# Expert-phase Pool start-up: zeroing of the `hl` padding and of the gather ring, and the order of Pool's memsets, gathers and scatter-adds

A Trainium2 kernel in raw Bass, reviewed for correctness before it was run.

## The reference

~~~python
import numpy as np
import jax
import jax.numpy as jnp
def _softmax(x, axis=-1):
    return jax.nn.softmax(x, axis=axis)
def _gelu(x):
    return jax.nn.gelu(x, approximate=True)
def _silu(x):
    return jax.nn.silu(x)
def _sigmoid(x):
    return jax.nn.sigmoid(x)
def _layernorm(x, axis=-1, eps=1e-05):
    m = jnp.mean(x, axis=axis, keepdims=True)
    v = jnp.var(x, axis=axis, keepdims=True)
    return (x - m) / jnp.sqrt(v + eps)
def _scatter_add(tgt, idx, src, axis=0):
    return tgt.at[idx].add(src)
def _segment_sum(src, seg, n):
    return jax.ops.segment_sum(src, seg, n)
kernel_name = 'mk_decoder_preln_d1_seqx_r4_aaf2dd'
def setup_inputs(seed: int=0):
    np.random.seed(seed)
    _w = jnp.asarray
    def _rec_inputs():
        import jax
        import jax.numpy as jnp
        _rk = jax.random.key(seed)
        x = -0.0003929 + 0.9999 * jax.random.normal(jax.random.fold_in(_rk, 1), (4, 512, 512), jnp.float32)
        _lenS = 512 - jax.random.randint(jax.random.fold_in(_rk, 7), (4,), 0, max(1, 512 // 4) + 1, jnp.int32)
        _lenS2 = 512 - jax.random.randint(jax.random.fold_in(_rk, 8), (4,), 0, max(1, 512 // 4) + 1, jnp.int32)
        _ctx_2048P = jax.random.normal(jax.random.fold_in(_rk, 11), (4, 16, 512), jnp.float32)
        _ctx_2048c = jax.random.dirichlet(jax.random.fold_in(_rk, 511), 0.3 * jnp.ones((16,), jnp.float32), (4, 512))
        _ctx_2048t = jnp.einsum('bsk,bkd->bsd', _ctx_2048c, _ctx_2048P)
        _ctx_2048t = _ctx_2048t * jax.lax.rsqrt(jnp.mean(jnp.square(_ctx_2048t)) + 1e-12) * 0.953939
        ctx_2048 = -0.000514642 + 1.00011 * (_ctx_2048t + 0.3 * jax.random.normal(jax.random.fold_in(_rk, 611), (4, 512, 512), jnp.float32))
        return (x, ctx_2048)
    x, ctx_2048 = _rec_inputs()
    def _L0_attn_setup():
        import jax, jax.numpy as jnp
        import numpy as np
        EMBED_DIM = 512
        NUM_HEADS = 16
        HEAD_DIM = EMBED_DIM // NUM_HEADS
        WINDOW = 128
        THETA = 10000.0
        def _rope_cos_sin(seq_len, dim, dtype):
            inv_freq = 1.0 / THETA ** (jnp.arange(0, dim, 2, dtype=jnp.float32) / dim)
            t = jnp.arange(seq_len, dtype=jnp.float32)
            angles = t[:, None] * inv_freq[None, :]
            angles = jnp.repeat(angles, 2, axis=-1)
            return (jnp.cos(angles).astype(dtype), jnp.sin(angles).astype(dtype))
        def _rotate_half(x):
            x2 = x.reshape(*x.shape[:-1], x.shape[-1] // 2, 2)
            rot = jnp.stack([-x2[..., 1], x2[..., 0]], axis=-1)
            return rot.reshape(x.shape)
        key = jax.random.key(seed)
        k1, k2, k3, k4 = jax.random.split(key, 4)
        x = jax.random.normal(k1, (2, 512, EMBED_DIM), dtype=jnp.float32)
        scale = 1.0 / np.sqrt(EMBED_DIM)
        W_qkv = jax.random.normal(k2, (EMBED_DIM, 3 * EMBED_DIM), dtype=jnp.float32) * scale
        W_out = jax.random.normal(k3, (EMBED_DIM, EMBED_DIM), dtype=jnp.float32) * scale
        b_out = jax.random.normal(k4, (EMBED_DIM,), dtype=jnp.float32) * 0.01
        return {'x': x, 'W_qkv': W_qkv, 'W_out': W_out, 'b_out': b_out}
    _L0_attn_all = _L0_attn_setup()
    _L0_attn_in = {k: v for k, v in _L0_attn_all.items() if k in ('W_qkv', 'W_out', 'b_out')}
    del _L0_attn_all
    def _L0_xattn_setup():
        import jax, jax.numpy as jnp
        import numpy as np
        DIM = 512
        NHEADS = 32
        HEAD_DIM = DIM // NHEADS
        EPS = 1e-06
        def _rmsnorm(t):
            return t * jax.lax.rsqrt(jnp.mean(t * t, axis=-1, keepdims=True) + EPS)
        key = jax.random.key(seed)
        kx, kc, kq, kk, kv = jax.random.split(key, 5)
        x = jax.random.normal(kx, (2, 1024, DIM), dtype=jnp.float32)
        context = jax.random.normal(kc, (2, 128, DIM), dtype=jnp.float32)
        std = 0.02
        Wq = jax.random.normal(kq, (DIM, DIM), dtype=jnp.float32) * std
        Wk = jax.random.normal(kk, (DIM, DIM), dtype=jnp.float32) * std
        Wv = jax.random.normal(kv, (DIM, DIM), dtype=jnp.float32) * std
        return {'x': x, 'context': context, 'Wq': Wq, 'Wk': Wk, 'Wv': Wv}
    _L0_xattn_all = _L0_xattn_setup()
    _L0_xattn_in = {k: v for k, v in _L0_xattn_all.items() if k in ('Wq', 'Wk', 'Wv')}
    del _L0_xattn_all
    def _L0_ffn_setup():
        import jax, jax.numpy as jnp
        import numpy as np
        B, S, D = (2, 512, 512)
        E, I, TOPK = (64, 192, 8)
        M = B * S
        CAP = 2 * (M * TOPK) // E
        def _moe(x, router_weight, gate_proj, up_proj, down_proj):
            b, s, d = x.shape
            xf = x.reshape(-1, d)
            m = xf.shape[0]
            logits = xf @ router_weight
            probs = jax.nn.softmax(logits.astype(jnp.float32), axis=-1)
            topw, topi = jax.lax.top_k(probs, TOPK)
            topw = topw / topw.sum(axis=-1, keepdims=True)
            flat_e = topi.reshape(-1)
            flat_w = topw.reshape(-1).astype(x.dtype)
            order = jnp.argsort(flat_e)
            se = flat_e[order]
            tok = order // TOPK
            counts = jax.ops.segment_sum(jnp.ones_like(flat_e), flat_e, num_segments=E)
            starts = jnp.cumsum(counts) - counts
            pos = jnp.arange(m * TOPK) - starts[se]
            valid = pos < CAP
            posc = jnp.minimum(pos, CAP - 1)
            xe = jnp.zeros((E, CAP, d), x.dtype).at[se, pos].set(xf[tok], mode='drop')
            h = jax.nn.silu(jnp.einsum('ecd,edi->eci', xe, gate_proj)) * jnp.einsum('ecd,edi->eci', xe, up_proj)
            ye = jnp.einsum('eci,eid->ecd', h, down_proj)
            contrib = jnp.where(valid[:, None], ye[se, posc], 0.0) * flat_w[order][:, None]
            out = jnp.zeros((m, d), x.dtype).at[tok].add(contrib)
            return out.reshape(b, s, d)
        key = jax.random.key(seed)
        k0, k1, k2, k3, k4 = jax.random.split(key, 5)
        return {'x': jax.random.normal(k0, (B, S, D), jnp.float32), 'router_weight': jax.random.normal(k1, (D, E), jnp.float32) * 0.02, 'gate_proj': jax.random.normal(k2, (E, D, I), jnp.float32) * 0.02, 'up_proj': jax.random.normal(k3, (E, D, I), jnp.float32) * 0.02, 'down_proj': jax.random.normal(k4, (E, I, D), jnp.float32) * 0.02}
    _L0_ffn_all = _L0_ffn_setup()
    _L0_ffn_in = {k: v for k, v in _L0_ffn_all.items() if k in ('router_weight', 'gate_proj', 'up_proj', 'down_proj')}
    del _L0_ffn_all
    return {'x': x, 'ctx_2048': ctx_2048, 'L0_attn_W_qkv': _L0_attn_in['W_qkv'], 'L0_attn_W_out': _L0_attn_in['W_out'], 'L0_attn_b_out': _L0_attn_in['b_out'], 'L0_xattn_Wq': _L0_xattn_in['Wq'], 'L0_xattn_Wk': _L0_xattn_in['Wk'], 'L0_xattn_Wv': _L0_xattn_in['Wv'], 'L0_ffn_router_weight': _L0_ffn_in['router_weight'], 'L0_ffn_gate_proj': _L0_ffn_in['gate_proj'], 'L0_ffn_up_proj': _L0_ffn_in['up_proj'], 'L0_ffn_down_proj': _L0_ffn_in['down_proj']}
def reference(x, ctx_2048, L0_attn_W_qkv, L0_attn_W_out, L0_attn_b_out, L0_xattn_Wq, L0_xattn_Wk, L0_xattn_Wv, L0_ffn_router_weight, L0_ffn_gate_proj, L0_ffn_up_proj, L0_ffn_down_proj):
    import jax
    import jax.numpy as jnp
    def _L0_attn_ref(x, W_qkv, W_out, b_out):
        import jax, jax.numpy as jnp
        import numpy as np
        EMBED_DIM = 512
        NUM_HEADS = 16
        HEAD_DIM = EMBED_DIM // NUM_HEADS
        WINDOW = 128
        THETA = 10000.0
        def _rope_cos_sin(seq_len, dim, dtype):
            inv_freq = 1.0 / THETA ** (jnp.arange(0, dim, 2, dtype=jnp.float32) / dim)
            t = jnp.arange(seq_len, dtype=jnp.float32)
            angles = t[:, None] * inv_freq[None, :]
            angles = jnp.repeat(angles, 2, axis=-1)
            return (jnp.cos(angles).astype(dtype), jnp.sin(angles).astype(dtype))
        def _rotate_half(x):
            x2 = x.reshape(*x.shape[:-1], x.shape[-1] // 2, 2)
            rot = jnp.stack([-x2[..., 1], x2[..., 0]], axis=-1)
            return rot.reshape(x.shape)
        b, l, e = x.shape
        qkv = jnp.einsum('ble,ef->blf', x, W_qkv)
        qkv = qkv.reshape(b, l, NUM_HEADS, HEAD_DIM, 3)
        qkv = jnp.moveaxis(qkv, (4, 2), (0, 2))
        q, k, v = (qkv[0], qkv[1], qkv[2])
        cos, sin = _rope_cos_sin(l, HEAD_DIM, x.dtype)
        q = q * cos + _rotate_half(q) * sin
        k = k * cos + _rotate_half(k) * sin
        i = jnp.arange(l)[:, None]
        j = jnp.arange(l)[None, :]
        mask = (j <= i) & (j >= i - WINDOW)
        scale = 1.0 / np.sqrt(HEAD_DIM)
        scores = jnp.einsum('bhid,bhjd->bhij', q, k) * scale
        scores = jnp.where(mask, scores, jnp.finfo(scores.dtype).min)
        attn = jax.nn.softmax(scores, axis=-1)
        out = jnp.einsum('bhij,bhjd->bhid', attn, v)
        out = jnp.moveaxis(out, 1, 2).reshape(b, l, e)
        return jnp.einsum('ble,ef->blf', out, W_out) + b_out
    def _L0_xattn_ref(x, context, Wq, Wk, Wv):
        import jax, jax.numpy as jnp
        import numpy as np
        DIM = 512
        NHEADS = 32
        HEAD_DIM = DIM // NHEADS
        EPS = 1e-06
        def _rmsnorm(t):
            return t * jax.lax.rsqrt(jnp.mean(t * t, axis=-1, keepdims=True) + EPS)
        b, n, _ = x.shape
        m = context.shape[1]
        q = x @ Wq.T
        k_raw = context @ Wk.T
        v_raw = context @ Wv.T
        q = q.reshape(b, n, NHEADS, HEAD_DIM).transpose(0, 2, 1, 3)
        kv = jnp.concatenate([k_raw, v_raw], axis=-1)
        kv = kv.reshape(b, m, NHEADS, HEAD_DIM, 2)
        k = kv[..., 0].transpose(0, 2, 1, 3)
        v = kv[..., 1].transpose(0, 2, 1, 3)
        q = _rmsnorm(q)
        k = _rmsnorm(k)
        scale = HEAD_DIM ** (-0.5)
        scores = jnp.einsum('bhnd,bhmd->bhnm', q, k) * scale
        attn = jax.nn.softmax(scores, axis=-1)
        out = jnp.einsum('bhnm,bhmd->bhnd', attn, v)
        return out.transpose(0, 2, 1, 3).reshape(b, n, NHEADS * HEAD_DIM)
    def _L0_ffn_ref(x, router_weight, gate_proj, up_proj, down_proj):
        import jax, jax.numpy as jnp
        import numpy as np
        B, S, D = (2, 512, 512)
        E, I, TOPK = (64, 192, 8)
        M = B * S
        CAP = 2 * (M * TOPK) // E
        def _moe(x, router_weight, gate_proj, up_proj, down_proj):
            b, s, d = x.shape
            xf = x.reshape(-1, d)
            m = xf.shape[0]
            logits = xf @ router_weight
            probs = jax.nn.softmax(logits.astype(jnp.float32), axis=-1)
            topw, topi = jax.lax.top_k(probs, TOPK)
            topw = topw / topw.sum(axis=-1, keepdims=True)
            flat_e = topi.reshape(-1)
            flat_w = topw.reshape(-1).astype(x.dtype)
            order = jnp.argsort(flat_e)
            se = flat_e[order]
            tok = order // TOPK
            counts = jax.ops.segment_sum(jnp.ones_like(flat_e), flat_e, num_segments=E)
            starts = jnp.cumsum(counts) - counts
            pos = jnp.arange(m * TOPK) - starts[se]
            valid = pos < CAP
            posc = jnp.minimum(pos, CAP - 1)
            xe = jnp.zeros((E, CAP, d), x.dtype).at[se, pos].set(xf[tok], mode='drop')
            h = jax.nn.silu(jnp.einsum('ecd,edi->eci', xe, gate_proj)) * jnp.einsum('ecd,edi->eci', xe, up_proj)
            ye = jnp.einsum('eci,eid->ecd', h, down_proj)
            contrib = jnp.where(valid[:, None], ye[se, posc], 0.0) * flat_w[order][:, None]
            out = jnp.zeros((m, d), x.dtype).at[tok].add(contrib)
            return out.reshape(b, s, d)
        return _moe(x, router_weight, gate_proj, up_proj, down_proj)
    x = x + _L0_attn_ref(_layernorm(x, axis=-1), L0_attn_W_qkv, L0_attn_W_out, L0_attn_b_out)
    x = x + _L0_xattn_ref(_layernorm(x, axis=-1), ctx_2048, L0_xattn_Wq, L0_xattn_Wk, L0_xattn_Wv)
    x = x + _L0_ffn_ref(_layernorm(x, axis=-1), L0_ffn_router_weight, L0_ffn_gate_proj, L0_ffn_up_proj, L0_ffn_down_proj)
    return x
_drawn_inputs = setup_inputs
def setup_inputs(seed=0):
    import zlib
    import numpy as np
    out = dict(_drawn_inputs(seed))
    spreads = {}
    factors = {'L0_attn_b_out': 6.238,
     'L0_ffn_router_weight': 6.001,
     'L0_ffn_gate_proj': 5.774,
     'L0_ffn_up_proj': 5.661,
     'L0_ffn_down_proj': 5.655}
    for name, (base, spread) in spreads.items():
        noise = np.random.default_rng([zlib.crc32(name.encode()), seed]).standard_normal(out[name].shape)
        drawn = base * np.exp(spread * noise) if base else spread * noise
        out[name] = jnp.asarray(drawn.astype(out[name].dtype))
    for name, factor in factors.items():
        out[name] = (out[name] * factor).astype(out[name].dtype)
    return out
~~~

## The kernel before

This version failed with a data race:

~~~text
RaceCondition: Serialization hazard (Pool instruction with Q7 core 0 writing SBUF partitions 64-79 then Pool instruction with Q7 core 4 writing SBUF partitions 64-79): the earlier instruction is Pool instruction #177 and engine Pool is only synchronized with Pool instructions through #176 when the current instruction issues; two Q7 cores both reading, or both writing, the same 16 SBUF partitions at the same time can corrupt data and hang the Pool engine (seen on trn2 hardware). Make the Pool engine wait for the earlier instruction's completion before it issues the current one.
Earlier instruction:
I-9052 :  PL Memset out=[dt.float32@ex_hl_set+65792:[[1024, 64], [512, 2], [1, 256]]] mode=Const constant=0  update:S[ex_zero]++1
Current instruction:
I-9053 :  PL Memset out=[dt.float32@ex_xg_set:[[4608, 128], [1, 1152]]] mode=Const constant=0  update:S[ex_empty]++1
~~~

Parts that the change does not touch are left out, as marked.

~~~python
from contextlib import ExitStack
import concourse.bass as bass
from concourse import mybir
F32 = mybir.dt.float32
F32R = mybir.dt.float32r
BF16 = mybir.dt.bfloat16
I32 = mybir.dt.int32
U32 = mybir.dt.uint32
ALU = mybir.AluOpType
ACT = mybir.ActivationFunctionType
AX = mybir.AxisListType
P = 128
B, S, D = 4, 512, 512
T = S // P
NT = B * T
C = D // P
H1, D1 = 16, 32
H2, D2 = 32, 16
E, I, TOPK = 64, 192, 8
CAP = 256
CT = CAP // P
XW = D + E
LN_EPS, RMS_EPS = 1e-5, 1e-6
MASKED = -1e30
START = 2
K_IDENT, K_TRI, K_MASK, K_ROPE = 0, 128, 256, 256 + 3 * 256
K_IOTA = K_ROPE + 4 * T * D1
K_TOK = K_IOTA + P
K_COLS = K_TOK + NT
class Phase:
    def __init__(self, nc, ctx, tag):
        self.nc, self.ctx, self.tag, self.sems = nc, ctx, tag, []
    def sb(self, name, shape, dt=F32):
        return self.ctx.enter_context(self.nc.sbuf_tensor(f"{self.tag}_{name}", shape, dt))
    def ps(self, name, shape, dt=F32):
        return self.ctx.enter_context(self.nc.psum_tensor(f"{self.tag}_{name}", shape, dt))
    def sem(self, name):
        self.sems.append(self.ctx.enter_context(self.nc.semaphore(f"{self.tag}_{name}")))
# ... lines 39 to 513 left out
def cross_attention(nc, ident, stage, w_w, context, w_router, x1, x2, xn3, logits):
    W2 = 4 * D2
    PAIRS = H2 // 2
    G = H2 // 4
    with ExitStack() as ctx:
# ... lines 519 to 609 left out
        KQ = 2 * T
# ... lines 611 to 614 left out
        UNITS = G * T * 2
        PER_SLOT = [len(range(i, UNITS, 3)) for i in range(3)]
        def reads(engine, upto):
            return sum(u % 2 == engine for u in range(upto))
        READS = reads(0, 4 * KQ)
# ... lines 620 to 890 left out
        def _(pe):
# ... lines 892 to 991 left out
            def middle(b):
# ... lines 993 to 1004 left out
                WORK = G * T
# ... lines 1006 to 1015 left out
class ExpertWeights:
    AHEAD = 4
# ... lines 1018 to 1035 left out
def route(nc, consts, logits, target, xn3, weights_of, odd_sum):
    NONE = E * CAP
    with ExitStack() as ctx:
# ... lines 1039 to 1068 left out
        zero = m.sb("zero", [P, D])
        s_zero, st_zero = m.sem("zeroed"), m.sem("st_zero")
        pos = m.ps("pos", [P, 2, NT // 2, E])
        count = m.ps("count", [P, 2, NT // 2, E])
# ... lines 1073 to 1077 left out
        CUT = NT * 11 // 16
# ... lines 1079 to 1087 left out
        def _(sp):
            sp.dma_start(k_sb[:], consts).then_inc(ld, 16)
            for e in range(weights_of.AHEAD):
                weights_of.load_gate_up(sp, e, e)
                weights_of.load_down(sp, e, e)
            sp.wait_ge(s_zero, 1)
            sp.dma_start(odd_sum.rearrange("(n p) d -> p n d", p=P),
                         zero[:].unsqueeze(1).to_broadcast([P, NT, D])).then_inc(st_zero, 16)
# ... lines 1096 to 1100 left out
        def _(pool):
            pool.memset(nothing[:].bitcast(F32), 0.0).then_inc(s_c, 1)
            pool.memset(zero[:], 0.0).then_inc(s_zero, 1)
            pool.wait_ge(s_place, 1)
            pool.tensor_tensor(picked[:, CUT:], onehot[:, CUT:],
                               place[:, CUT:].unsqueeze(2).to_broadcast([P, NT - CUT, TOPK, E]), ALU.mult).then_inc(s_picked, 1)
        @block.scalar
        def _(act):
            act.wait_ge(s_top, 1)
            act.activation(diff[:], diff[:], ACT.Exp).then_inc(s_exp, 1)
            act.activation(gates[:], gates[:], ACT.Exp).then_inc(s_exp, 1)
            act.wait_ge(s_c, 2)
            with act.Fori(0, NT // 2) as r:
                for i in range(2):
                    n = 2 * r + i
                    act.wait_ge(s_col, START + n + 1)
                    act.wait_ge(s_add, START + n - 1)
                    act.activation(column_id[:, i], is_column[:, i], ACT.Copy,
                                   scale=token1[:, bass.ds(n, 1)]).then_inc(s_id, 1)
        @block.tensor
        def _(pe):
            for out, matrix, done in ((count, ones, s_count), (pos, tri, s_pos)):
                for i in range(2):
                    pe.wait_ge(s_onehot, 1 + i)
                    for k in range(TOPK):
                        last = pe.matmul(out[:, i], matrix[:], onehot[:, i * NT // 2:(i + 1) * NT // 2, k, :],
                                         start=(k == 0), stop=(k == TOPK - 1))
                    last.then_inc(done, 1)
            pe.wait_ge(s_c, 1)
            pe.matmul(table[:], nothing[:, 0], nothing[:, 0], start=True, stop=False)
            with pe.Fori(0, NT // 2) as r:
                for i in range(2):
                    pe.wait_ge(s_id, START + 2 * r + i + 1)
                    pe.wait_ge(s_row, START + 2 * r + i + 1)
                    for k in range(TOPK):
                        last = pe.matmul(table[:], is_row[:, i, k], column_id[:, i, k], start=False, stop=False)
                    last.then_inc(s_add, 1)
            pe.matmul(table[:], nothing[:, 0], nothing[:, 0], start=False, stop=True).then_inc(s_table, 1)
        @block.vector
        def _(dve):
            steps = [0]
            def then(ins):
                steps[0] += 1
                ins.then_inc(s_d, 1)
                dve.wait_ge(s_d, steps[0])
            for n in range(NT):
                last = dve.max(top[:, n], logits[:, n])
            then(last)
            for n in range(NT):
                last = dve.max_index(index[:, n], top[:, n], logits[:, n])
            then(last)
            dve.tensor_tensor(gates[:], logits[:], top[:, :, 0:1].to_broadcast([P, NT, E]), ALU.subtract)
            dve.tensor_tensor(diff[:], top[:], top[:, :, 0:1].to_broadcast([P, NT, TOPK]), ALU.subtract).then_inc(s_top, 1)
            then(dve.tensor_copy(indexf[:], index[:]))
            dve.wait_ge(ld, 16)
            dve.wait_ge(s_c, 1)
            dve.tensor_scalar(token1[:], k_sb[:, K_TOK:K_TOK + NT], 1.0, None, ALU.add).then_inc(s_c, 1)
            dve.tensor_scalar(spare[:], k_sb[:, K_TOK:K_TOK + CT], float(NT * P + 1), None, ALU.add)
            dve.tensor_copy(tri[:], k_sb[:, K_TRI:K_TRI + P])
            dve.memset(ones[:], 1.0)
            dve.tensor_scalar(first[:, 0], iota, float(CAP), None, ALU.mult)
            then(dve.tensor_scalar(full[:], iota, float(CAP), float(CAP), ALU.mult, ALU.add))
            for i in range(2):
                half = slice(i * NT // 2, (i + 1) * NT // 2)
                dve.tensor_tensor(onehot[:, half].rearrange("p n k e -> p (n k) e"),
                                  indexf[:, half].rearrange("p n k -> p (n k)").unsqueeze(2)
                                  .to_broadcast([P, NT // 2 * TOPK, E]),
                                  iota.unsqueeze(1).to_broadcast([P, NT // 2 * TOPK, E]), ALU.is_equal).then_inc(s_onehot, 1)
            for n in range(1, NT):
                if (n - 1) % (NT // 2) == 0:
                    dve.wait_ge(s_count, 1 + (n - 1) // (NT // 2))
                then(dve.tensor_tensor(first[:, n], first[:, n - 1], count[:, (n - 1) // (NT // 2), (n - 1) % (NT // 2)],
                                       ALU.add))
            dve.wait_ge(s_pos, 2)
            then(dve.tensor_tensor(place[:], pos[:].rearrange("p a n e -> p (a n) e"), first[:], ALU.add))
            then(dve.tensor_tensor(over[:], place[:], full[:].unsqueeze(1).to_broadcast([P, NT, E]), ALU.is_ge))
            then(dve.tensor_scalar(over[:], over[:], float(2 * NONE), None, ALU.mult))
            dve.tensor_tensor(place[:], place[:], over[:], ALU.add).then_inc(s_place, 1)
            dve.wait_ge(s_place, 1)
            then(dve.tensor_tensor(picked[:, 0:CUT], onehot[:, 0:CUT],
                                   place[:, 0:CUT].unsqueeze(2).to_broadcast([P, CUT, TOPK, E]), ALU.mult))
            dve.wait_ge(s_picked, 1)
            then(dve.tensor_reduce(slotf[:], picked[:], AX.X, ALU.add))
            then(dve.tensor_scalar(slotf[:], slotf[:], float(NONE), None, ALU.min))
            then(dve.tensor_scalar(row[:], indexf[:], -float(CAP), None, ALU.mult))
            then(dve.tensor_tensor(row[:], row[:], slotf[:], ALU.add))
            then(dve.tensor_scalar(upper[:], row[:], float(P), None, ALU.is_ge))
            dve.tensor_scalar(column[:], indexf[:], float(CT), None, ALU.mult)
            then(dve.tensor_scalar(less[:], upper[:], -float(P), None, ALU.mult))
            dve.tensor_tensor(row[:], row[:], less[:], ALU.add)
            then(dve.tensor_tensor(column[:], column[:], upper[:], ALU.add))
            with dve.Fori(0, NT // 2) as r:
                for i in range(2):
                    n = 2 * r + i
                    dve.wait_ge(s_add, START + n - 1)
                    dve.tensor_tensor(is_column[:, i], numbers, column[:, bass.ds(n, 1)].rearrange("p a k -> p (a k)")
                                      .unsqueeze(2).to_broadcast([P, TOPK, P]), ALU.is_equal).then_inc(s_col, 1)
                    dve.tensor_tensor(is_row[:, i], numbers, row[:, bass.ds(n, 1)].rearrange("p a k -> p (a k)")
                                      .unsqueeze(2).to_broadcast([P, TOPK, P]), ALU.is_equal).then_inc(s_row, 1)
            dve.wait_ge(s_exp, 2)
            then(dve.tensor_reduce(total[:], diff[:], AX.X, ALU.add))
            then(dve.reciprocal(total[:], total[:]))
            dve.tensor_tensor(gates[:], gates[:], total[:].unsqueeze(2).to_broadcast([P, NT, E]),
                              ALU.mult).then_inc(s_gates, 1)
            dve.wait_ge(s_table, 1)
            then(dve.tensor_copy(held[:].rearrange("p e j -> p (e j)"), table[:]))
            then(dve.tensor_scalar(empty[:], held[:], 0.0, None, ALU.is_equal))
            then(dve.tensor_tensor(empty[:], empty[:], spare[:].unsqueeze(1).to_broadcast([P, E, CT]), ALU.mult))
            then(dve.scalar_tensor_tensor(targetf[:], held[:], -1.0, empty[:], ALU.add, ALU.add))
            dve.tensor_copy(target[:], targetf[:].rearrange("p e j -> p (e j)")).then_inc(s_slot, 1)
            dve.wait_ge(s_slot, 1)
def experts(nc, ident, target, xn3, weights_of, odd_sum, out):
    R = I - P
    RING, DL = weights_of.AHEAD, 2
    PIECES = 4
    out_pieces, odd_pieces = [a.rearrange("(i n) d -> i n d", i=PIECES) for a in (out, odd_sum)]
    with ExitStack() as ctx:
        m = Phase(nc, ctx, "ex")
        raw, rawd, ld_w, ld_d = weights_of.raw, weights_of.rawd, weights_of.ld_w, weights_of.ld_d
        wh = m.sb("wh", [P, 2, C, 3, P], F32R)
        wl = m.sb("wl", [P, 2, C, 3, P], F32R)
        dh = m.sb("dh", [P, 2, 2, D], F32R)
        dl = m.sb("dl", [P, 2, D], F32R)
        xg = m.sb("xg", [P, RING, CT, XW])
        xh = m.sb("xh", [P, 2, C, CAP], F32R)
        xl = m.sb("xl", [P, 2, C, CAP], F32R)
        sg = m.sb("sg", [P, 2, 2, CAP])
        h = m.sb("h", [P, 2, 2, CAP])
        hh = m.sb("hh", [P, 2, 2, CAP], F32R)
        hl = m.sb("hl", [P, 2, 2, CAP], F32R)
        y = m.sb("y", [P, RING, CT, D])
        bx = [m.ps(f"bx{i}", [P, C, P]) for i in range(2)]
        ba = [m.ps(f"ba{i}", [P, 2, CAP]) for i in range(2)]
        bb = [m.ps(f"bb{i}", [P, CAP]) for i in range(2)]
        by = [m.ps(f"by{i}", [P, D]) for i in range(2)]
        ld_g = [m.sem(f"ld_g{k}") for k in range(RING)]
        st_y = [m.sem(f"st_y{k}") for k in range(RING)]
        st_out, s_zero, s_empty = m.sem("st_out"), m.sem("zero"), m.sem("empty")
        counters = []
        def counter(name):
            counters.append(m.sem(name))
            return counters[-1]
        s_wh, s_wl, s_dh, s_dl, s_xT, s_xh, s_xl, s_gu = [counter(n) for n in "wh wl dh dl xT xh xl gu".split()]
        s_sg, s_h, s_hh, s_hl, s_dn, s_yA, s_yD = [counter(n) for n in "sg h hh hl dn yA yD".split()]
        with nc.Block() as block:
            @block.sync
            def _(sp):
                for c in counters:
                    sp.sem_inc(c, START)
        def wait(eng, sem, count):
            if not isinstance(count, int) or count > 0:
                eng.wait_ge(sem, START + count)
        ROUNDS = (E - RING - 1) // RING
        def loop(eng, first, step, last):
            first()
            for e in range(RING + 1):
                step(e, e % RING, e // RING)
            with eng.Fori(1, ROUNDS) as r:
                for k in range(1, RING + 1):
                    step(RING * r + k, k % RING, r + k // RING)
            for e in range(RING * ROUNDS + 1, E):
                step(e, e % RING, e // RING)
            last()
        def gate_of(e):
            return slice(D + e, D + e + 1) if isinstance(e, int) else bass.ds(e + D, 1)
        block = m.main_block()
        @block.sync
        def _(sp):
            def step(e, k, r):
                if not isinstance(e, int) or e < E - RING:
                    wait(sp, s_wl, 2 * e + 2)
                    weights_of.load_gate_up(sp, e + RING, k)
                    wait(sp, s_dl, DL * e + DL)
                    weights_of.load_down(sp, e + RING, k)
            loop(sp, lambda: None, step, lambda: None)
        @block.gpsimd
        def _(pool):
            def gather(e):
                if e >= RING:
                    pool.wait_ge(s_yA, START + e - RING + 1)
                    pool.wait_ge(s_yD, START + e - RING + 1)
                for j in range(CT):
                    at = CT * e + j
                    pool.indirect_dma_start(out=xg[:, e % RING, j, :], out_offset=None, in_=xn3,
                                            in_offset=bass.IndirectOffsetOnAxis(target[:, at:at + 1], 0),
                                            bounds_check=NT * P - 1, oob_is_err=False).then_inc(ld_g[e % RING], 16)
            def add(e):
                pool.wait_ge(s_yA, START + e + 1)
                pool.wait_ge(s_yD, START + e + 1)
                if e > 1:
                    pool.wait_ge(st_y[(e - 2) % RING], 16 * CT * ((e - 2) // RING + 1))
                for j in range(CT):
                    at = CT * e + j
                    pool.indirect_dma_start(out=odd_sum if e % 2 else out, out_offset=bass.IndirectOffsetOnAxis(target[:, at:at + 1], 0),
                                            in_=y[:, e % RING, j, :], in_offset=None, bounds_check=NT * P - 1,
                                            oob_is_err=False, compute_op=ALU.add)\
                        .then_inc(st_y[e % RING], 16)
            pool.memset(hl[R:2 * R, :, 1].bitcast(F32), 0.0).then_inc(s_zero, 1)
            def empty(k):
                pool.memset(xg[:, k], 0.0).then_inc(s_empty, 1)
            for e in range(2):
                empty(e)
                pool.wait_ge(s_empty, e + 1)
                gather(e)
            for e in range(E):
                if e + 2 < RING:
                    empty(e + 2)
                    pool.wait_ge(s_empty, e + 3)
                if e + 2 < E:
                    gather(e + 2)
                if e >= 2:
                    add(e - 2)
            add(E - 2)
            add(E - 1)
            for k in range(RING):
                pool.wait_ge(st_y[k], 16 * CT * E // RING)
            for i in range(PIECES):
                pool.dma_start(out_pieces[i], odd_pieces[i], accum_op=ALU.add, max_dma_last_dim=8192).then_inc(st_out, 16)
            pool.wait_ge(st_out, 16 * PIECES)
        def weight_parts(i, k):
            both = raw[:, k].rearrange("p n c f -> p c n f")
            yield both[:, :, :, 0:P], wh[:, i, :, 0:2, :], wl[:, i, :, 0:2, :]
            yield both[:, :, :, P:I], *(w[:, i, :, 2, :].rearrange("p c (n f) -> p c n f", n=2) for w in (wh, wl))
        @block.scalar
        def _(act):
            def weights(e, i, k, r):
                act.wait_ge(ld_w[k], 32 * (r + 1))
                wait(act, s_gu, e - 1)
                for src, hi, _ in weight_parts(i, k):
                    act.activation(hi, src, ACT.Copy).then_inc(s_wh, 1)
            def down_weights(e, i, k, r):
                act.wait_ge(ld_d[k], 32 * (r + 1))
                wait(act, s_dn, 2 * e - 2)
                act.activation(dh[:, i, 0], rawd[:, k, 0], ACT.Copy).then_inc(s_dh, 1)
                act.activation(dh[0:R, i, 1], rawd[0:R, k, 1], ACT.Copy).then_inc(s_dh, 1)
            def tokens(e, i):
                for j in range(CT):
                    act.wait_ge(s_xT, START + CT * e + j + 1)
                    act.activation(xh[:, i, :, j * P:(j + 1) * P], bx[j][:], ACT.Copy).then_inc(s_xh, 1)
            def inner(e, i):
                act.wait_ge(s_gu, START + e + 1)
                act.activation(sg[:, i, 0], ba[i][:, 0], ACT.Silu).then_inc(s_sg, 1)
                act.activation(sg[0:R, i, 1], bb[i][0:R], ACT.Silu).then_inc(s_sg, 1)
            def inner_high(e, i):
                act.wait_ge(s_h, START + 2 * e + 2)
                act.activation(hh[:, i, 0], h[:, i, 0], ACT.Copy).then_inc(s_hh, 1)
                act.activation(hh[0:R, i, 1], h[0:R, i, 1], ACT.Copy).then_inc(s_hh, 1)
                act.activation(hh[R:2 * R, i, 1], h[0:R, i, 1], ACT.Copy).then_inc(s_hh, 1)
            def store(e, k, r):
                act.wait_ge(s_dn, START + 2 * e + 1)
                if not isinstance(e, int) or e >= RING:
                    act.wait_ge(st_y[k], 16 * CT * r)
                act.activation(y[:, k, 0], by[0][:], ACT.Copy,
                               scale=xg[:, k, 0, gate_of(e)]).then_inc(s_yA, 1)
            def first():
                weights(0, 0, 0, 0)
                down_weights(0, 0, 0, 0)
                tokens(0, 0)
            def step(e, k, r):
                ahead = not isinstance(e, int) or e < E - 1
                i, turn = k % 2, ((k + 1) % RING, r + (k + 1) // RING)
                if ahead:
                    weights(e + 1, 1 - i, *turn)
                inner(e, i)
                if ahead:
                    tokens(e + 1, 1 - i)
                inner_high(e, i)
                if not isinstance(e, int) or e > 0:
                    store(e - 1, (k - 1) % RING, r - (k == 0))
                if ahead:
                    down_weights(e + 1, 1 - i, *turn)
            loop(act, first, step, lambda: store(E - 1, (E - 1) % RING, (E - 1) // RING))
        @block.vector
        def _(dve):
            def weights(e, i, k):
                dve.wait_ge(s_wh, START + 2 * e + 2)
                for src, hi, lo in weight_parts(i, k):
                    dve.tensor_tensor(lo, src, hi.bitcast(F32), ALU.subtract).then_inc(s_wl, 1)
            def down_weights(e, i, k):
                dve.wait_ge(s_dh, START + 2 * e + 1)
                dve.tensor_tensor(dl[:, i], rawd[:, k, 0], dh[:, i, 0].bitcast(F32), ALU.subtract).then_inc(s_dl, 1)
                dve.wait_ge(s_dh, START + 2 * e + 2)
                dve.tensor_tensor(dh[R:2 * R, i, 1], rawd[0:R, k, 1], dh[0:R, i, 1].bitcast(F32),
                                  ALU.subtract).then_inc(s_dl, 1)
            def tokens(e, i):
                for j in range(CT):
                    dve.wait_ge(s_xh, START + CT * e + j + 1)
                    at = slice(j * P, (j + 1) * P)
                    dve.tensor_tensor(xl[:, i, :, at], bx[j][:], xh[:, i, :, at].bitcast(F32), ALU.subtract).then_inc(s_xl, 1)
            def inner(e, i):
                dve.wait_ge(s_sg, START + 2 * e + 2)
                dve.tensor_tensor(h[:, i, 0], ba[i][:, 1], sg[:, i, 0], ALU.mult).then_inc(s_h, 1)
                dve.tensor_tensor(h[0:R, i, 1], bb[i][R:2 * R], sg[0:R, i, 1], ALU.mult).then_inc(s_h, 1)
            def inner_low(e, i):
                dve.wait_ge(s_hh, START + 3 * e + 2)
                dve.tensor_tensor(hl[:, i, 0], h[:, i, 0], hh[:, i, 0].bitcast(F32), ALU.subtract).then_inc(s_hl, 1)
                dve.tensor_tensor(hl[0:R, i, 1], h[0:R, i, 1], hh[0:R, i, 1].bitcast(F32), ALU.subtract).then_inc(s_hl, 1)
            def store(e, k, r):
                dve.wait_ge(s_dn, START + 2 * e + 2)
                if not isinstance(e, int) or e >= RING:
                    dve.wait_ge(st_y[k], 16 * CT * r)
                dve.tensor_scalar(y[:, k, 1], by[1][:], xg[:, k, 1, gate_of(e)], None, ALU.mult).then_inc(s_yD, 1)
            def first():
                weights(0, 0, 0)
                tokens(0, 0)
                down_weights(0, 0, 0)
            def step(e, k, r):
                ahead = not isinstance(e, int) or e < E - 1
                i = k % 2
                if ahead:
                    weights(e + 1, 1 - i, (k + 1) % RING)
                inner(e, i)
                if ahead:
                    tokens(e + 1, 1 - i)
                inner_low(e, i)
                if not isinstance(e, int) or e > 0:
                    store(e - 1, (k - 1) % RING, r - (k == 0))
                if ahead:
                    down_weights(e + 1, 1 - i, (k + 1) % RING)
            loop(dve, first, step, lambda: store(E - 1, (E - 1) % RING, (E - 1) // RING))
        @block.tensor
        def _(pe):
            def turn(e, k, r):
                pe.wait_ge(ld_g[k], 16 * CT * (r + 1))
                for j in range(CT):
                    wait(pe, s_xl, CT * e + j - 1)
                    for c in range(C):
                        last = pe.transpose(bx[j][:, c, :], xg[:, k, j, c * P:(c + 1) * P], ident[:])
                    last.then_inc(s_xT, 1)
            def up(e, i):
                pe.wait_ge(s_wl, START + 2 * e + 2)
                pe.wait_ge(s_xl, START + CT * e + CT)
                wait(pe, s_h, 2 * e - 2)
                for n, out in enumerate((ba[i][:, 0], ba[i][:, 1], bb[i][:])):
                    last = product(pe, out, lambda c: wh[:, i, c, n], lambda c: wl[:, i, c, n], lambda c: xh[:, i, c],
                                   lambda c: xl[:, i, c], C)
                last.then_inc(s_gu, 1)
            def down(e, i):
                pe.wait_ge(s_dl, START + 2 * e + 2)
                pe.wait_ge(s_hh, START + 3 * e + 3)
                pe.wait_ge(s_hl, START + 2 * e + 2)
                for j in range(CT):
                    wait(pe, (s_yA, s_yD)[j], e)
                    at = slice(j * P, (j + 1) * P)
                    product(pe, by[j][:], lambda c: hh[:, i, 0, at], lambda c: hl[:, i, 0, at], lambda c: dh[:, i, 0],
                            lambda c: dl[:, i], 1, stop=False)
                    pe.matmul(by[j][:], hh[:, i, 1, at], dh[:, i, 1], start=False, stop=False)
                    pe.matmul(by[j][:], hl[:, i, 1, at], dh[:, i, 1], start=False, stop=True).then_inc(s_dn, 1)
            def first():
                pe.wait_ge(s_zero, 1)
                turn(0, 0, 0)
            def step(e, k, r):
                i = k % 2
                up(e, i)
                if not isinstance(e, int) or e < E - 1:
                    turn(e + 1, (k + 1) % RING, r + (k + 1) // RING)
                if not isinstance(e, int) or e > 0:
                    down(e - 1, 1 - i)
            loop(pe, first, step, lambda: down(E - 1, 1))
def decoder_layer(nc, consts, x, context, w_qkv, w_out, b_out, wq, wk, wv, w_router, w_gate, w_up, w_down, out):
    def tiles(a):
        return a.rearrange("b (t p) d -> (b t) p d", p=P)
    x1 = nc.dram_tensor("x1", (NT, P, D), F32).ap()
    xn3 = nc.dram_tensor("xn3", (NT, P, XW), F32).ap()
    rows = out.rearrange("b s d -> (b s) d")
    x2 = rows.rearrange("(n p) d -> n p d", p=P)
    with ExitStack() as ctx:
        ident, logits = [ctx.enter_context(nc.sbuf_tensor(*a)) for a in (("ident", [P, P], F32), ("logits", [P, NT, E], F32))]
        with nc.sbuf_tensor("stage", [P, 3 * C * D], F32) as stage, nc.semaphore("ld_wq") as ld_q, \
                nc.semaphore("ld_wk") as ld_k, nc.semaphore("ld_wv") as ld_v:
            w_w = (ld_q, ld_k, ld_v)
            def prefetch(sp):
                for i, w in enumerate((wq, wk, wv)):
                    sp.dma_start(stage[:, i * C * D:(i + 1) * C * D].rearrange("p (c d) -> p c d", c=C),
                                 w.rearrange("(c p) d -> p c d", p=P)).then_inc(w_w[i], 16)
            self_attention(nc, consts, ident, prefetch, tiles(x), w_qkv, w_out, b_out, x1)
            cross_attention(nc, ident, stage, w_w, tiles(context), w_router, x1, x2, xn3, logits)
            with nc.Block() as block:
                @block.sync
                def _(sp):
                    for s in w_w:
                        sp.sem_clear(s)
        target = ctx.enter_context(nc.sbuf_tensor("target", [P, E * CT], I32))
        weights_of = ExpertWeights(nc, ctx, w_gate, w_up, w_down)
        odd_sum = nc.dram_tensor("odd_sum", (NT * P, D), F32).ap()
        route(nc, consts, logits, target, xn3, weights_of, odd_sum)
        experts(nc, ident, target, xn3.rearrange("n p d -> (n p) d"), weights_of, odd_sum, rows)
def constants():
    import numpy as np
    i = np.arange(P)
    k = np.zeros((P, K_COLS), np.float32)
    k[:, K_IDENT:K_IDENT + P] = np.eye(P)
    k[:, K_TRI:K_TRI + P] = i[:, None] < i[None, :]
    own = np.where(i[None, :] <= i[:, None], 0.0, MASKED)
    past = np.where(i[None, :] >= i[:, None], 0.0, MASKED)
    none = np.full((P, P), MASKED)
    for n, pair in enumerate(((own, past), (past, own), (own, none))):
        k[:, K_MASK + n * 2 * P:K_MASK + (n + 1) * 2 * P] = np.concatenate(pair, 1)
    inv_freq = (1.0 / np.float32(10000.0) ** (np.arange(0, D1, 2, dtype=np.float32) / np.float32(D1))).astype(np.float32)
    angles = np.repeat(np.arange(S, dtype=np.float32)[:, None] * inv_freq[None, :], 2, axis=-1)
    sign = np.where(np.arange(D1) % 2 == 0, -1.0, 1.0)
# ... lines 1502 to 1509 left out
_INS = ["x", "ctx_2048", "L0_attn_W_qkv", "L0_attn_W_out", "L0_attn_b_out", "L0_xattn_Wq", "L0_xattn_Wk", "L0_xattn_Wv",
        "L0_ffn_router_weight", "L0_ffn_gate_proj", "L0_ffn_up_proj", "L0_ffn_down_proj"]
def kernel(**inputs):
# ... lines 1513 to 1519 left out
    for name, a in arrays.items():
        args.append(nc.dram_tensor(name, a.shape, mybir.dt.from_np(a.dtype), kind="ExternalInput").ap())
    out = nc.dram_tensor("out_0_dram", (B, S, D), F32, kind="ExternalOutput").ap()
# ... lines 1523 to 1526 left out
~~~

## The change

The expert phase zeroes the unused half of `hl` and each slot of the gather ring `xg` on Pool, so that rows skipped by the out-of-bounds check hold zeros and not unwritten memory. The change makes Pool wait for the `hl` memset to complete before it begins clearing ring slots. The two memsets cover overlapping partitions with different Q7 cores, so program order alone does not separate them. The remaining pipeline of gathers, expert products and even/odd scatter-adds is meant to stay as it was.

~~~diff
--- before.py
+++ after.py
@@ -1297,8 +1297,9 @@
                         .then_inc(st_y[e % RING], 16)
             pool.memset(hl[R:2 * R, :, 1].bitcast(F32), 0.0).then_inc(s_zero, 1)
             def empty(k):
                 pool.memset(xg[:, k], 0.0).then_inc(s_empty, 1)
+            pool.wait_ge(s_zero, 1)
             for e in range(2):
                 empty(e)
                 pool.wait_ge(s_empty, e + 1)
                 gather(e)
~~~

## The check

The check is the build for the chip, then a run in the instruction-level simulator with its race detector on. The run must end, and the outputs must be finite and agree with the reference within bounds. The ways it can end:

A. it passes
B. a data race: two accesses to the same memory (SBUF, PSUM or DRAM) that nothing orders, a PSUM bank conflict among them
C. a semaphore race: a wait that different increments can meet, or an increment or clear that is not ordered with a wait and can change what the wait sees
D. deadlock or hang: instructions wait on each other for ever, whether the build finds the cycle, the simulator stops, or the run times out
E. NaN or inf turns up in an output or on the way
F. wrong values: finite, but they differ from the reference by more than the check allows
G. a read of memory that was never written or still holds another tile's data, or an access out of bounds
H. the build refuses the kernel: no space, an operand or instruction that the hardware rules do not allow, or a check of the builder such as low-precision accumulation
I. the chip stops the program with an error

## The review, before the run

**Pool memset order, the reported hazard.** `hl[R:2 * R, :, 1]` starts at partition 64, so core 0 writes partitions 64-79. `xg[:, 0]` starts at partition 0, so core 4 writes the same 16 partitions. The Trainium skill's "GPSIMD Engine Reference" says consecutive Pool instructions are no barrier between cores and that the cure is a wait on the producer's semaphore. The new `pool.wait_ge(s_zero, 1)` is that wait. The `hl` memset carries `.then_inc(s_zero, 1)`, and it is the only increment of the semaphore. PE also waits for 1 in `first()`, and nothing decrements it, so two waiters are harmless and Pool cannot block on itself.

**Remaining Pool memset pairs.** `empty(0)` and `empty(1)` are each followed by a wait of `e + 1`, that is 1 and 2. `empty(2)` and `empty(3)` are followed by `e + 3`, that is 3 and 4. Four increments meet four waits, each before the next memset. All four start at partition 0. Pool issues no other compute instruction in this phase, so no second pair of this kind is left.

**Memset, then gather into the same slot.** The `s_empty` wait precedes `gather(k)` for slots 0 to 3. Later gathers reuse slots holding finite data. Empty table entries become 2048 or more, above `bounds_check=NT * P - 1`, so they are skipped on both gather and scatter.

**`xg` reuse.** `gather(e)` waits for `s_yA` and `s_yD` at `START + e - 3`, which is `store(e-4)`. That store follows `down`, `up` and `turn` of the same expert, so PE's transposes and both gate reads are finished.

**`y` and the DRAM sums.** `store(e)` waits for `16 * CT * r`, so `add(e-4)` has landed. `add(e)` waits for `st_y` of `e-2`, the last writer of the same tensor (`out` or `odd_sum`). The two DMAs of one expert touch distinct token rows. The final wait is 16·2·64/4 = 512 per slot, matching 16 experts of two DMAs. The four closing accumulates use disjoint pieces, and the wait for 64 matches.

**Pool liveness.** At iteration e, `gather(e+2)` needs `store(e-2)`, which runs in step e-1 and needs `gather(e)` through `tokens(e)`. `store(e)` for e ≥ 4 needs `add(e-4)`, issued at Pool iteration e-2. No cycle appears.

**Loop trips.** `ROUNDS` is 59 // 4 = 14. `Fori(1, 14)` covers experts 5 to 56, and the tail begins at 57. SP's largest loop-time load is expert 60, in range.

**PE, ACT and DVE buffers.**
- `bx[j]`: `CT * e + j - 1` equals the count after `xl(e-1, j)`.
- `ba`/`bb`: `2 * e - 2` covers both reads of expert e-2.
- `by[j]`: wait `e` covers `store(e-1)`.
- `hh`: the DVE wait is `3 * e + 2`, which leaves out the third ACT copy. `down` waits for `3 * e + 3` before the next use of that parity, so overwriting `h` is ordered through `s_gu` and `s_sg`.
- `raw`/`rawd`: reloads wait for `s_wl` and `s_dl`, after both readers.

**Numerics.** Each expert product keeps high·high, high·low and low·high. For the 64-row remainder, `dh[R:2R]` holds the low part and `hl[R:2R]` is zero, so the sum is right. Capacity 256 and token-major order match the reference. The extra wait alters no value.

**Least trusted place.** The earlier run stopped at the second Pool memset of this phase, so nothing shown proves that the scatter-adds and the DRAM-to-DRAM `accum_op` at the end were ever simulated. The Trainium skill's "DMA: Bandwidth & Descriptors" permits accumulation from the GpSimd queue and warns of concurrent accesses to the same bytes; the waits above separate those. The completion wait for the `odd_sum` zero-fill lies in lines left out and is taken on trust.

Chances: A 0.81, B 0.07, C 0.02, D 0.02, E 0.01, F 0.04, G 0.01, H 0.01, I 0.01.

Forecast: A

## The result

The version passed the check. It also gave the right result on a Trainium2 chip.

## Why

**What decides it.** Two runs differ by one line, `pool.wait_ge(s_zero, 1)`. Without it the race detector stopped at the pair I-9052 and I-9053. With it the check passed, and the chip also gave the right result. The reported race was therefore real to the detector, and this wait closes it.

**The two memsets.** `hl[R:2 * R, :, 1]` has R = 192 - 128 = 64, so it starts at partition 64. The tool text gives those first 16 partitions, 64-79, to core 0. `xg[:, k]` starts at partition 0, and core 4 takes 64-79 there. The bytes differ, but the partitions are the same, and that is what the detector reports. The tool text asks for a Pool wait on the earlier instruction's completion before the current one issues.

The new wait stands after the `hl` memset and before the loop that calls `empty(e)`. The memset carries `.then_inc(s_zero, 1)`, so the wait is for completion, not issue. PE's own `pe.wait_ge(s_zero, 1)` orders only PE and could not have served.

**Why the wait cannot hang.** `s_zero` is not in `counters`, so it does not receive the START offset of 2. Its one increment meets a threshold of 1. Written as `START + 1`, the wait would have asked for 3, and Pool would have stopped there for ever (not run). A wait on `s_empty` at that place would also hang, since its first increment comes later in Pool's own order (not run).

**The later ring memsets.** `empty(0)` and `empty(1)` are followed by waits for 1 and 2. In the main loop, e = 0 and e = 1 call `empty(2)` and `empty(3)`, followed by waits for 3 and 4. For e of 2 and above, `if e + 2 < RING` is false. Each memset is complete before the next, and each slot is zero before its first gather. All four cover the same 128 partitions from partition 0.

**Why the zeros matter.** Skipped rows are not written by the indirect DMA, and PE transposes the whole tile. Without the memset a skipped row would keep whatever its bytes held before (not run). `hl[R:2 * R, :, 1]` must be zero because `pe.matmul(by[j][:], hl[:, i, 1, at], dh[:, i, 1], start=False, stop=True)` contracts over all 128 partitions, and `dh[R:2R]` holds the low part of the weights there.

**Reuse of slots and sums.** `gather(e)` waits until `s_yA` and `s_yD` reach START + e - 3, so expert e - 4 has finished with the slot. `add(e)` waits for `st_y` of e - 2, the previous writer of the same DRAM sum. A threshold of one expert less would have let the accumulates of experts e - 2 and e, which can share token rows of one tensor, overlap (not run). The two DMAs of one expert have no wait between them; they touch distinct token rows. Before the closing accumulates, each slot waits for 16 * 2 * 64 / 4 = 512, which equals 16 experts of two DMAs.

**What is not settled.** No run removed any other wait, so the need for each of them rests on the code alone. No chip run of the earlier version is shown, so whether that race would have changed this kernel's result is unknown.

## On a chip

A simulator pass with ordered accesses does not by itself show how the scatter-adds behave in real time: the Trainium skill's "DMA: Bandwidth & Descriptors" says an accumulate reads its destination and writes it later with nothing holding the bytes, so the chip relies on the `st_y` waits in the code and, for the two DMAs of one expert, on their distinct token rows. Here the chip run gave the right result, which agrees with that ordering, although the result does not say how many times it was run.

## The review in hindsight

The forecast was right. The deciding step was "The new `pool.wait_ge(s_zero, 1)` is that wait", joined to the count that `s_zero` has one increment and that PE's wait on it takes nothing away. The review then did the more useful work of looking for a second pair of the same kind: "Four increments meet four waits, each before the next memset." That closed the chance that the detector would merely move on to the next memset.

One gap is real but small. "Pool issues no other compute instruction in this phase" sets aside the indirect DMAs, whose descriptors the Q7 cores also generate, and which stand between the memsets. The review did not ask whether a gather followed by the next `empty` could raise the same kind of hazard. In the passing run the detector reported no such hazard for this kernel; the review had not argued it.

## What to carry to other kernels

When two Pool instructions with no wait between them start at different partitions, compare which Q7 core serves which 16 partitions, not only which bytes each reads or writes; disjoint bytes can still be reported. Put a wait on the earlier instruction's completion semaphore on Pool itself, since a wait on another engine does not by itself order Pool with Pool. After such a repair, check that the threshold matches that semaphore's own starting value, and walk the remaining Pool instructions for another pair of the same kind.
